# A change to a kernel

A Trainium2 kernel in raw Bass. Each change is traced through the code before it is run; then its result is given, and at the end why.

## The inputs

From the reference program:

~~~python
kernel_name = 'mk_macaron_d2_jaxref_r8_5c6e75'
~~~

The reference program's inputs, by name, type and shape:

~~~text
L0_attn_x: float32 [8, 512, 128]
L0_attn_A: float32 [32, 32]
L0_attn_Bm: float32 [32, 32]
L0_attn_C: float32 [128, 32]
L0_attn_D: float32 [128]
L0_attn_W_in: float32 [32, 128]
L0_attn_b_in: float32 [32]
L0_ffn_gate_w: float32 [8, 128]
L0_ffn_w1: float32 [8, 128, 512]
L0_ffn_b1: float32 [8, 512]
L0_ffn_w2: float32 [8, 512, 128]
L0_ffn_b2: float32 [8, 128]
L1_attn_w_qkv: float32 [128, 384]
L1_attn_w_out: float32 [128, 128]
L1_ffn_ln_gamma: float32 [128]
L1_ffn_ln_beta: float32 [128]
L1_ffn_mu: float32 [128, 16, 16]
L1_ffn_scale: float32 [1]
L1_ffn_w1: float32 [16, 128, 32]
L1_ffn_b1: float32 [16, 32]
L1_ffn_w2: float32 [16, 32, 128]
L1_ffn_b2: float32 [16, 128]
~~~

## The kernel

This version passes the check below. Parts that the changes do not touch are left out, as marked.

~~~python
from contextlib import ExitStack
import concourse.bass as bass
import numpy as np
from concourse import mybir
F32 = mybir.dt.float32
BF16 = mybir.dt.bfloat16
I32 = mybir.dt.int32
ALU = mybir.AluOpType
ACT = mybir.ActivationFunctionType
AX = mybir.AxisListType
P = 128
B, S, D = 8, 512, 128
T = B * S // P
TB = S // P
# ... lines 15 to 20 left out
ME, MS, MH = 16, 16, 32
SLOTS = ME * MS
# ... lines 23 to 67 left out
    def __init__(self, engine, sem, n=0):
        self.engine, self.sem, self.n = engine, sem, n
# ... lines 70 to 78 left out
def build(nc, a, consts, rotary, out, xhat_dram, yrow_dram, stages="fsf"):
    ctx = ExitStack()
    with ctx:
# ... lines 82 to 85 left out
        psum = ctx.enter_context(nc.psum_tensor("psum", [P, 8 * 512], F32))
        bank = [psum[:, 512 * i:512 * i + 512] for i in range(8)]
        psum_pair = [psum[:, 1024 * i + 1024:1024 * i + 2048] for i in range(2)]
        x = sb("x", [P, T, D])
        cst = sb("cst", [P, C_ALL])
        ident = cst[:, C_ID:C_ID + P]
        tri = sb("tri", [P, P], BF16)
        ones_bf = sb("ones_bf", [P, P], BF16)
        iota_bf = sb("iota_bf", [P, P], BF16)
        half_stats = sb("half_stats", [P, T, 6])
        st = sb("st", [P, 10, T])
        mean, rstd, shift_by = st[:, 0, :], st[:, 1, :], st[:, 9, :]
        xh = sb("xh", [P, 8, D])
        xT = sb("xT", [P, 2, S])
        arena = sb("arena", [P, 2 * B * S])
        arena2 = sb("arena2", [P, 10752])
        arena3 = sb("arena3", [P, 2 * TB * E_LEN])
        arena4 = sb("arena4", [P, 8192])
        def carve(area, at, shape, dt=F32):
            n = int(np.prod(shape)) * (2 if dt == BF16 else 4) // 4
            v = area[:, at:at + n]
            if dt != F32:
                v = v.bitcast(dt)
            names = "abcde"[:len(shape)]
            return v.rearrange(f"p ({' '.join(names)}) -> p {' '.join(names)}", **dict(zip(names[1:], shape[1:]))) if len(shape) > 1 else v
        w1 = arena2[:, 0:4096].rearrange("p (e f) -> p e f", e=E)
        w2 = arena2[:, 4096:8192].rearrange("p (e c d) -> p e c d", e=E, c=FC)
        b2rows = arena2[:, 10240:10752].bitcast(BF16)
        ones3 = sb("ones3", [P, P], BF16)
        BN = E * D // P
        bsplit = carve(arena4, 6100, (2, BN))
        bparts = carve(arena4, 6228, (3, BN), BF16)
        gate_b1T = sb("gate_b1T", [P, E + E * FC])
        gateT, b1T = gate_b1T[:, 0:E], gate_b1T[:, E:]
        b1_quarters = arena4[0:E * FC, 6528:6528 + P]
        gate_rows = arena4[0:E, 6400:6400 + D]
        r_log = carve(arena4, 0, (E, T))
        r_exp = carve(arena4, 256, (E, T))
        r_eq = carve(arena4, 512, (E, T))
        r_one = carve(arena4, 768, (E, T))
        r_onebf = carve(arena4, 5840, (E, T), BF16)
        r_tot = carve(arena4, 1024, (E, T))
        r_scan = carve(arena4, 1280, (E, T))
        r_t = carve(arena4, 1536, (8, T))
        r_e = sb("r_e", [P, 8, E])
        r_ti = sb("r_ti", [P, 3, T], I32)
        r_ei = sb("r_ei", [P, 2, E], I32)
        expert_cmp = carve(arena4, 5248, (ROWS, E))[0:1]
        expert_f = sb("expert_f", [1, ROWS])
        expert_of = sb("expert_of", [1, ROWS], I32)
        lane_hot = arena[:, 4096:6144].bitcast(BF16).rearrange("p (t l) -> p t l", t=T)
        tile_hot = arena[:, 6144:6144 + 3 * T * ROWS // 2].bitcast(BF16).rearrange("p (m t r) -> p m t r", m=3, t=T)
        inv = arena4[:, 5600:5600 + 2 * ROWS]
        inv_v = carve(arena4, 5700, (3, ROWS))
        gather_row = sb("gather_row", [P, ROWS], I32)
        scatter_row = sb("scatter_row", [P, ROWS], I32)
        xg = carve(arena4, 1792, (AHEAD, D))
        xgT = carve(arena4, 2560, (2, P))
        w1_tile = carve(arena4, 2816, (2, F))
        hidT = carve(arena4, 3840, (2, FC, P))
        yg = carve(arena4, 4864, (3, D))
        yback = arena[:, 0:T * D].rearrange("p (t d) -> p t d", t=T)
        win_rows = arena3[0:N, 9600:9728]
        win_z = carve(arena3, 8448, (NJ, P))
        bm_rows = carve(arena3, 9472, (NJ, N))[0:N]
        bm_diag = arena3[:, 9216:9344]
        c_rows = carve(arena3, 9344, (NJ, N))
        c_diag = carve(arena3, 7936, (NJ, D))
        b_in = sb("b_in", [P, 1])
        d_rep = arena3[:, 9728:9856]
        a_pow = carve(arena3, 6144, (LEVELS, 64 + P))
        a_powT = carve(arena3, 8960, (2, P))
        u1 = carve(arena, 0, (B, P))
        state = carve(arena, 1024, (B, P))
        mu = sb("mu", [P, SLOTS])
        mu_t = carve(arena, 0, (2, SLOTS))
        gamma = sb("gamma", [P, D])
        beta = sb("beta", [P, D])
        mscale = sb("mscale", [P, 1])
        mw1 = sb("mw1", [P, ME, MH])
        mw2 = sb("mw2", [P, MG, D])
        mb1 = sb("mb1", [P, MG])
# ... lines 168 to 173 stand in the diff
        disp = arena2[:, 4096:6144].rearrange("p (h k s) -> p h k s", h=2, k=TB)
        slot_in = carve(arena2, 10240, (2, D))
        slotT = arena2[:, 6144:8192].rearrange("p (e b s) -> p e b s", e=ME, b=B)
        hid_diag = carve(arena3, 4096, (MG, B, MG, MS))
        slot_out = arena2[:, 8192:10240].rearrange("p (h b d) -> p h b d", h=2, b=B)
        neg_c = sb("neg_c", [P, B, TB])
        neg_d = sb("neg_d", [P, B, 2])
        sum_c = sb("sum_c", [P, T])
        inv_c = sb("inv_c", [P, T])
        sum_d = sb("sum_d", [P, B, 2])
        inv_d = sb("inv_d", [P, B, 2])
        rot = sb("rot", [P, R_ALL])
        cos, sin = rot[:, R_COS:R_COS + S], rot[:, R_SIN:R_SIN + S]
        mask = rot[:, R_MQ:R_MQ + S]
        masked_scores = cst[:, C_EM:C_EM + S].bitcast(BF16).rearrange("p (i s) -> p i s", i=2)
        ident_bf = sb("ident_bf", [P, P], BF16)
        wqkv = sb("wqkv", [P, 3 * D])
        wqk = sb("wqk", [P, 2, P])
        wqk_turned = sb("wqk_turned", [P, 2, P])
        wout = sb("wout", [P, D])
        q_stack = [carve(arena, 2048 * i, (H // 2, S), BF16) for i in range(STACKS)]
        k_stack = [carve(arena2, 2048 * i, (H // 2, S), BF16) for i in range(STACKS)]
        prob_e = [carve(arena3, TB * E_LEN * i, (TB, E_LEN)) for i in range(2)]
        v_aug = [carve(arena4, 2048 * i, (TB, H, 32)) for i in range(2)]
        o_t = [carve(arena4, 4096 + 2048 * i, (TB, S)) for i in range(2)]
        raw = sb("raw", [P, 2, S])
        swapped = carve(arena2, 8192, (2, S))
        cut = sb("cut", [P, 2, 3, S], BF16)
        row_max = sb("row_max", [P, 2, TB, H])
        m_left = sb("m_left", [P, TB, 2, H // 4])
        m_cut = sb("m_cut", [P, 2, TB, 2, 3, H // 4], BF16)
        m_rows = carve(arena2, 10240, (2, S), BF16)[0:3 * H // 2]
        o_den = sb("o_den", [P, H])
        o_tok = carve(arena2, 9216, (TB, D))
        o_hd = arena2[:, 9728:9728 + S]
        attw_in, att_w = sem("attw_in"), sem("att_w")
        mixw_in, mix_set = sem("mixw_in"), [sem(f"mix_set{i}") for i in range(4)]
        x_in = [sem(f"x_in{i}") for i in range(4)]
        cst_in, w1_in, w2_in, bias_in, biasrow_in = (sem(n) for n in (
            "cst_in", "w1_in", "w2_in", "bias_in", "biasrow_in"))
        gate_in, scanw_in, a_in = sem("gate_in"), sem("scanw_in"), sem("a_in")
        bf_ready, zeroed, bias_cut, turned_w, placed_w = (sem(n) for n in (
            "bf_ready", "zeroed", "bias_cut", "turned_w", "placed_w"))
        pow_mm, pow_kept, scan_kept = sem("pow_mm"), sem("pow_kept"), sem("scan_kept")
        stored_out, rows_zeroed = sem("stored_out"), sem("rows_zeroed")
        x_done = [sem(f"x_done{i}") for i in range(len(stages) + 1)]
        def mix_loads(sp):
            if "a" in stages:
                sp.dma_start(rot[:], rotary).then_inc(attw_in, 16)
                sp.dma_start(wqkv[:], a["L1_attn_w_qkv"]).then_inc(attw_in, 16)
                sp.dma_start(wout[:], a["L1_attn_w_out"]).then_inc(attw_in, 16)
            if "m" in stages:
                sp.dma_start(mu[:], a["L1_ffn_mu"].rearrange("d e s -> d (e s)")).then_inc(mixw_in, 16)
                sp.dma_start(gamma[:], a["L1_ffn_ln_gamma"].partition_broadcast(P)).then_inc(mixw_in, 16)
                sp.dma_start(beta[:], a["L1_ffn_ln_beta"].partition_broadcast(P)).then_inc(mixw_in, 16)
                sp.dma_start(mscale[:], a["L1_ffn_scale"].partition_broadcast(P)).then_inc(mixw_in, 16)
                sp.dma_start(mw1[:], a["L1_ffn_w1"].rearrange("e d h -> d e h")).then_inc(mixw_in, 16)
                for q in range(MG):
                    sp.dma_start(mw2[MH * q:MH * q + MH], a["L1_ffn_w2"].rearrange("(g q) h d -> q h g d", q=MG)[q]).then_inc(mixw_in, 16)
                    sp.dma_start(mb1[MH * q:MH * q + MH], a["L1_ffn_b1"].rearrange("(g q) h -> q h g", q=MG)[q],
                                 allow_slow_non_contiguous=True).then_inc(mixw_in, 16)
                for e in range(ME):
                    h, r = e // 8, MS * (e % 8)
                    sp.dma_start(mb2[r:r + MS, h, :], a["L1_ffn_b2"][e].partition_broadcast(MS)).then_inc(mixw_in, 16)
        def load_sync(sp):
            xin = a["L0_attn_x"].rearrange("b (k p) d -> p (b k) d", p=P)
            for i in range(4):
                sp.dma_start(x[:, 8 * i:8 * i + 8, :], xin[:, 8 * i:8 * i + 8, :]).then_inc(x_in[i], 16)
            if "f" not in stages:
                mix_loads(sp)
                return
            sp.dma_start(bsplit[:, 0, :], a["L0_ffn_b2"].rearrange("e f -> (e f)").rearrange("(p i) -> p i", p=P)).then_inc(bias_in, 16)
        def late_loads(sp):
            sp.dma_start(w1[:], a["L0_ffn_w1"].rearrange("e d f -> d e f")).then_inc(w1_in, 16)
            sp.dma_start(w2[:], a["L0_ffn_w2"].rearrange("e (c f) d -> f e c d", f=P)).then_inc(w2_in, 16)
            sp.wait_ge(bias_cut, 1)
            sp.wait_ge(rows_zeroed, 1)
            for r in range(3):
                sp.dma_start(b2rows[r:r + 1, :], bparts[:, r, :]).then_inc(biasrow_in, 16)
            mix_loads(sp)
# ... lines 254 to 308 left out
        def setup_tensor(pe):
            pe.wait_ge(cst_in, 16)
            pe.wait_ge(gate_in, 32)
            pe.transpose(bank[0][:, 0:E], gate_rows[:], ident[0:E, 0:E])
            pe.transpose(bank[0][:, E:E + E * FC], b1_quarters[:], ident[0:E * FC, 0:E * FC]).then_inc(turned_w, 1)
        def scan_setup_tensor(pe):
            pe.wait_ge(scanw_in, 16 * (2 + 3 * NJ))
            pe.wait_ge(a_in, 16 * NJ)
            pe.transpose(bank[4][:, 0:N], win_rows[:], ident[0:N, 0:N])
            pe.transpose(bank[4][:, 128:128 + N], bm_rows[:].rearrange("m j n -> m (j n)"), ident[0:N, 0:N])
            pe.transpose(bank[4][:, 256:256 + D], c_rows[:].rearrange("m j n -> m (j n)"), ident)
            pe.transpose(bank[4][:, 384:512], a_pow[:, 0, 64:], ident).then_inc(turned_w, 1)
# ... lines 321 to 331 left out
        def slots_unit_first(dve):
            dve.wait_ge(mixw_in, MIXW)
            nc.vector.tensor_tensor(mu_t[:, 0], mu[:], mu[:], ALU.mult).then_inc(mix_set[0], 1)
        def slots_unit_tensor(pe):
            pe.wait_ge(mix_set[0], 1)
            pe.matmul(bank[7][:, 0:SLOTS], cst[:, C_ONE:C_ONE + P], mu_t[:, 0], start=True, stop=True).then_inc(mix_set[1], 1)
            pe.wait_ge(mix_set[2], 1)
        def slots_unit_scalar(act):
            act.wait_ge(mix_set[1], 1)
            nc.scalar.activation(mu_t[:, 1], bank[7][:, 0:SLOTS], ACT.Sqrt).then_inc(mix_set[2], 1)
        def slots_unit_last(dve, chain):
# ... lines 343 to 345 left out
            nc.vector.tensor_tensor(mu[:], mu[:], mu_t[:, 1], ALU.mult).then_inc(mix_set[3], 1)
# ... lines 347 to 408 left out
        def normalise_vector(dve, n, s, at, g, stored=None, stored_at=None):
# ... lines 410 to 419 left out
        def normalise_scalar(act, n, s, at, stored=None, stored_at=None):
            def tiles(g):
# ... lines 422 to 430 left out
                for h in range(2):
                    act.wait_ge(s["turned"], at["turned"] + GT * g + TB * h + TB)
                    nc.scalar.copy(xT[:, h, :], bank[h][:]).then_inc(s["xT_ready"], 1)
# ... lines 434 to 438 left out
        FFN_COUNTS = dict(v=0, normed=BY_SCALAR, normed_v=BY_VECTOR, turned=T, xT_ready=B, gated=B, log_ready=1, exp_ready=1,
# ... lines 440 to 446 left out
        def ffn(n):
# ... lines 448 to 606 left out
            def tensor(pe):
                if n == stages.index("f"):
                    pe.wait_ge(placed_w, 1)
                for i in range(GROUPS):
                    for h in range(2):
                        for k in range(TB):
                            wait_normed(pe, s, at, GT * i + TB * h + k)
                            pe.transpose(bank[h][:, k * P:k * P + P], xh[:, 4 * h + k, :], ident).then_inc(s["turned"], 1)
                    for h in range(2):
                        pe.wait_ge(s["xT_ready"], at["xT_ready"] + 2 * i + h + 1)
                        for k in range(TB):
                            last = pe.matmul(bank[2][:, (8 * i + 4 * h + k) * E:(8 * i + 4 * h + k + 1) * E], xT[:, h, k * P:k * P + P],
# ... lines 619 to 641 left out
                def turn_in(j, k, have):
                    pe.wait_ge(gathered[k % AHEAD], at["gathered"][k % AHEAD] + have)
                    pe.transpose(bank[k % 2][:, 0:P], xg[:, k % AHEAD, :], ident).then_inc(s["g_turned"], 1)
# ... lines 645 to 689 left out
                    gather(j)
                for j in range(ROWS):
                    if j + AHEAD < ROWS:
                        gather(j + AHEAD)
                    pool.wait_ge(s["y_ready"], at["y_ready"] + j + 1)
                    pool.indirect_dma_start(yrow_dram, bass.IndirectOffsetOnAxis(scatter_row[:, j:j + 1], 0), yg[:, j % 3, :], None,
                                            bounds_check=T * P - 1, oob_is_err=False).then_inc(scattered[j % 3], 16)
            return dict(sync=sync, vector=vector, scalar=scalar, tensor=tensor, gpsimd=gpsimd)
        def scan(n):
            s = {k: sem(f"s{n}_{k}") for k in (
                "normed normed_v turned xT_ready u_mm u_kept ub_mm level_mm level_done d_added y_mm").split()}
            at = dict.fromkeys(s, 0)
            after_finish[n] = lambda dve, g: normalise_vector(dve, n, s, at, g)
            def vector(dve):
                for g in range(2):
                    dve.wait_ge(s["ub_mm"], g + 1)
                    nc.vector.tensor_copy(half(state, g), bank[4 + g][:]).then_inc(s["level_done"], 1)
                for l in range(LEVELS):
                    for g in range(2):
                        dve.wait_ge(s["level_mm"], 2 * l + g + 1)
                        dve.wait_ge(s["level_done"], 2 * l + g + 1)
                        nc.vector.tensor_tensor(half(state, g), half(state, g), bank[6 + g][:], ALU.add).then_inc(s["level_done"], 1)
                for b in range(B):
                    dve.wait_ge(s["y_mm"], b + 1)
                    dve.wait_ge(s["d_added"], b + 1)
                    tiles = x[:, TB * b:TB * b + TB, :].rearrange("p t d -> p (t d)")
                    nc.vector.tensor_tensor(tiles, tiles, bank[4 + b % 4][:], ALU.add).then_inc(x_done[n + 1], TB)
                    if b % 2:
                        stats_after(dve, n + 1, b // 2)
            def half(v, g):
                return v[:, 4 * g:4 * g + 4, :].rearrange("p b c -> p (b c)")
            def gpsimd(pool):
                pool.wait_ge(scanw_in, 16 * (2 + 3 * NJ))
                for b in range(B):
                    wait_normed(pool, s, at, TB * b + TB - 1)
                    tiles = x[:, TB * b:TB * b + TB, :]
                    pool.tensor_tensor(tiles, tiles, d_rep[:].unsqueeze(1).to_broadcast([P, TB, D]), ALU.add).then_inc(s["d_added"], 1)
            def scalar(act):
                normalise_scalar(act, n, s, at)
                act.wait_ge(scanw_in, 16 * (2 + 3 * NJ))
                for g in range(2):
                    act.wait_ge(s["u_mm"], 4 * g + 4)
                    nc.scalar.activation(half(u1, g), bank[2 + g][:], ACT.Identity, bias=b_in[:, 0:1]).then_inc(s["u_kept"], 1)
            def tensor(pe):
                for g in range(2):
                    for i in range(2):
                        for h in range(2):
                            for k in range(TB):
                                wait_normed(pe, s, at, 16 * g + 8 * i + 4 * h + k)
                                pe.transpose(bank[h][:, k * P:k * P + P], xh[:, 4 * h + k, :], ident).then_inc(s["turned"], 1)
                        for h in range(2):
                            pe.wait_ge(s["xT_ready"], 4 * g + 2 * i + h + 1)
                            for k in range(TB):
                                last = pe.matmul(bank[2 + g][:, (2 * i + h) * P:(2 * i + h + 1) * P], win_z[:, k, :],
                                                 xT[:, h, k * P:k * P + P], start=(k == 0), stop=(k == TB - 1))
                            last.then_inc(s["u_mm"], 1)
                for g in range(2):
                    pe.wait_ge(s["u_kept"], g + 1)
                    pe.matmul(bank[4 + g][:], bm_diag[:], half(u1, g), start=True, stop=True).then_inc(s["ub_mm"], 1)
                for l in range(LEVELS):
                    step = 1 << l
                    for g in range(2):
                        pe.wait_ge(s["level_done"], 2 * l + g + 1)
                        to = bank[6 + g][:].rearrange("p (b c) -> p b c", b=4)
                        h = state[:, 4 * g:4 * g + 4, :]
                        if step < P:
                            pe.matmul(to[:, :, step:], a_pow[:, l, 64:], h[:, :, 0:P - step], start=True, stop=True)
                            last = pe.matmul(to[:, :, 0:step], a_pow[:, l, 32:160], h[:, :, P - step:], start=True, stop=True)
                        else:
                            shift = N * step // P
                            last = pe.matmul(to, a_pow[:, l, 64 - shift:192 - shift], h, start=True, stop=True)
                        last.then_inc(s["level_mm"], 1)
                for b in range(B):
                    if b == 0:
                        pe.wait_ge(s["level_done"], 2 * LEVELS + 1)
                    if b == 3:
                        pe.wait_ge(s["level_done"], 2 * LEVELS + 2)
                    if b >= 4:
                        pe.wait_ge(x_done[n + 1], TB * (b - 3))
                    pe.matmul(bank[4 + b % 4][:], state[:, b, :], c_diag[:].rearrange("p j d -> p (j d)"), start=True, stop=True).then_inc(s["y_mm"], 1)
# ... lines 770 to 776 stand in the diff
        mix_sems = {k: sem(f"m_{k}") for k in MIX_COUNTS}
        def mix(n):
            s, at = mix_sems, {k: v * stages[:n].count("m") for k, v in MIX_COUNTS.items()}
            def centre_vector(dve, g):
                dve.wait_ge(ready_sem, GROUPS * n + g + 1)
                for t in range(GT * g + BY_ACT, GT * g + GT):
                    nc.vector.tensor_scalar(xn[:, t, :], x[:, t, :], mean[:, t:t + 1], rstd[:, t:t + 1],
                                            ALU.subtract, ALU.mult).then_inc(s["centered_v"], 1)
            after_finish[n] = centre_vector
            def vector(dve):
                chain = Chain(dve, s["v"], chains["m"])
                if early < 0 and n == stages.index("m"):
                    slots_unit_first(dve)
                    slots_unit_last(dve, chain)
                for b in range(B):
                    dve.wait_ge(s["scaled"], at["scaled"] + b + 1)
                    tiles = xn[:, TB * b:TB * b + TB, :]
                    nc.vector.tensor_tensor(tiles, tiles, beta[:].unsqueeze(1).to_broadcast([P, TB, D]), ALU.add).then_inc(s["xn"], 1)
                norm, unit = st[:, 3, :], st[:, 4, :]
                for half in range(2):
                    c = slice(T // 2 * half, T // 2 * half + T // 2)
                    dve.wait_ge(s["norm_sqrt"], at["norm_sqrt"] + half + 1)
                    chain(nc.vector.tensor_scalar(norm[:, c], st[:, 2, c], 1e-12, None, ALU.max))
                    chain(nc.vector.reciprocal(unit[:, c], norm[:, c]))
                    nc.vector.tensor_scalar(unit[:, c], unit[:, c], mscale[:, 0:1], None, ALU.mult).then_inc(s["unit_ready"], 1)
                def max_c(b):
                    for j in range(2):
# ... lines 804 to 809 stand in the diff
                        nc.vector.tensor_reduce(neg_d[:, bass.ds(b, 1), j:j + 1], bank[4 + j][:], AX.X, ALU.max, negate=True).then_inc(s["max_d"], 1)
                def keep_c(b):
                    dve.wait_ge(s["turn_c1"], at["turn_c1"] + b + 1)
                    nc.vector.tensor_copy(combT[:, 1, bass.ds(b, 1), :], bank[7][:]).then_inc(s["kept_c1"], 1)
                def keep_d(b, h):
                    dve.wait_ge(s["turn_d1"], at["turn_d1"] + b + 1)
                    nc.vector.tensor_copy(disp[:, h, 2:4, :].rearrange("p k s -> p (k s)"), bank[7][:]).then_inc(s["kept_d1"], 1)
                    nc.vector.reciprocal(inv_d[:, bass.ds(b, 1), :], sum_d[:, bass.ds(b, 1), :]).then_inc(s["weights"], 1)
                def keep_in(b):
                    dve.wait_ge(s["in_mm"], at["in_mm"] + b + 1)
                    dve.wait_ge(s["weights"], at["weights"] + b + 1)
                    for j in range(2):
                        nc.vector.tensor_scalar(slot_in[:, j, :], bank[1][:, j * D:j * D + D], inv_d[:, bass.ds(b, 1), j:j + 1], None,
                                                ALU.mult).then_inc(s["in_kept"], 1)
# ... lines 824 to 833 stand in the diff
                    step(2 * i + 1, 1)
                    step(2 * i + 2, 0)
                keep_c(7)
                keep_d(7, 1)
                keep_in(7)
                chain(nc.vector.reciprocal(inv_c[:], sum_c[:]))
                chain(nc.vector.tensor_scalar(inv_c[:], inv_c[:], 0.5, None, ALU.mult))
                chains["m"] = chain.n
                if n + 1 == stages.index("a"):
                    dve.wait_ge(attw_in, 48)
                    nc.vector.tensor_copy(ident_bf[:], ident)
                    for m in range(2):
                        w = wqkv[:, m * D:m * D + D].rearrange("p (a h d) -> p a d h", a=2, d=DH)
                        for half in range(2):
                            nc.vector.tensor_copy(wqk[:, m, :].rearrange("p (a d h) -> p a d h", a=2, d=DH)[:, half], w[:, half])
                            turned = wqk_turned[:, m, :].rearrange("p (a d h) -> p a d h", a=2, d=DH)[:, half]
                            nc.vector.tensor_copy(turned[:, 0:DH // 2], w[:, half, DH // 2:])
                            last = nc.vector.tensor_copy(turned[:, DH // 2:], w[:, half, 0:DH // 2])
                    last.then_inc(att_w, 1)
                for h in range(2):
                    for j in range(2):
                        dve.wait_ge(s["out_mm"], at["out_mm"] + 2 * h + j + 1)
                        nc.vector.tensor_tensor(slot_out[:, h, 4 * j:4 * j + 4, :], bank[2 + 2 * h + j][:].rearrange("p (b d) -> p b d", b=4),
                                                mb2[:, h, :].unsqueeze(1).to_broadcast([P, 4, D]), ALU.add).then_inc(s["out_kept"], 1)
                for b in range(B):
                    dve.wait_ge(s["y_mm"], at["y_mm"] + b + 1)
                    for k in range(TB):
                        t = TB * b + k
                        nc.vector.scalar_tensor_tensor(x[:, t, :], bank[Y_BANK[b % 4]][:, k * D:k * D + D], inv_c[:, t:t + 1], x[:, t, :],
                                                       ALU.mult, ALU.add).then_inc(x_done[n + 1], 1)
                    if b % 2:
                        stats_after(dve, n + 1, b // 2)
            Y_BANK = (6, 0, 1, 4)
            def gpsimd(pool):
                pool.wait_ge(mixw_in, MIXW)
                for b in range(B):
                    if b % 2 == 0:
                        pool.wait_ge(s["centered"], at["centered"] + BY_ACT * (b // 2) + TB)
                    else:
                        pool.wait_ge(s["centered"], at["centered"] + BY_ACT * (b // 2 + 1))
                        pool.wait_ge(s["centered_v"], at["centered_v"] + (GT - BY_ACT) * (b // 2 + 1))
                    tiles = xn[:, TB * b:TB * b + TB, :]
                    pool.tensor_tensor(tiles, tiles, gamma[:].unsqueeze(1).to_broadcast([P, TB, D]), ALU.mult).then_inc(s["scaled"], 1)
                def units(b):
                    pool.wait_ge(s["unit_ready"], at["unit_ready"] + b // (B // 2) + 1)
                    h = b % 2
                    tiles = slice(TB * b, TB * b + TB)
                    if b >= 2:
                        pool.wait_ge(s["turned"], at["turned"] + TB * (b - 1))
                    pool.tensor_tensor(xh[:, TB * h:TB * h + TB, :], xn[:, tiles, :], st[:, 4, tiles].unsqueeze(2).to_broadcast([P, TB, D]),
                                       ALU.mult).then_inc(s["unit"], 1)
                for b in range(B):
                    units(b)
                pool.memset(hid_diag[:], 0.0).then_inc(s["cleared"], 1)
            def scalar(act):
                def centre(g):
                    act.wait_ge(ready_sem, GROUPS * n + g + 1)
                    for t in range(GT * g, GT * g + BY_ACT):
                        nc.scalar.activation(xn[:, t, :], x[:, t, :], ACT.Identity, bias=shift_by[:, t:t + 1],
                                             scale=rstd[:, t:t + 1]).then_inc(s["centered"], 1)
                def squares(half):
                    for t in range(T // 2 * half, T // 2 * half + T // 2):
                        if t % TB == 0:
                            act.wait_ge(s["xn"], at["xn"] + t // TB + 1)
                        if t >= GT:
                            act.wait_ge(s["squared"], at["squared"] + t - GT + 1)
                        nc.scalar.activation(square[:, t % GT, :], xn[:, t, :], ACT.Square, accum_out=st[:, 5, t:t + 1]).then_inc(s["squared"], 1)
                    act.wait_ge(s["squared"], at["squared"] + T // 2 * half + T // 2)
                    c = slice(T // 2 * half, T // 2 * half + T // 2)
                    nc.scalar.activation(st[:, 2, c], st[:, 5, c], ACT.Sqrt).then_inc(s["norm_sqrt"], 1)
                def copy_xT(b, h):
                    act.wait_ge(s["turned"], at["turned"] + TB * b + TB)
                    nc.scalar.copy(xT[:, h, :], bank[0][:]).then_inc(s["xT_ready"], 1)
                def exp_c(b, h):
                    for k in range(TB):
                        t = bass.ds(TB * b + k, 1)
                        act.wait_ge(s["max_c"], at["max_c"] + 2 * b + k // 2 + 1)
                        nc.scalar.activation(comb[:, h, k, :], bank[2 + k // 2][:, SLOTS * (k % 2):SLOTS * (k % 2) + SLOTS], ACT.Exp,
                                             bias=neg_c[:, bass.ds(b, 1), k:k + 1], accum_out=sum_c[:, t]).then_inc(s["exp_c"], 1)
                def exp_d(b, h):
                    for j in range(2):
                        act.wait_ge(s["max_d"], at["max_d"] + 2 * b + j + 1)
                        nc.scalar.activation(disp_s[:, h, j, :], bank[4 + j][:], ACT.Exp, bias=neg_d[:, bass.ds(b, 1), j:j + 1],
                                             accum_out=sum_d[:, bass.ds(b, 1), j:j + 1]).then_inc(s["exp_d"], 1)
                def keep_c(b):
                    act.wait_ge(s["turn_c0"], at["turn_c0"] + b + 1)
                    nc.scalar.copy(combT[:, 0, bass.ds(b, 1), :], bank[6][:]).then_inc(s["kept_c0"], 1)
                def keep_d(b, h):
                    act.wait_ge(s["turn_d0"], at["turn_d0"] + b + 1)
                    nc.scalar.copy(disp[:, h, 0:2, :].rearrange("p k s -> p (k s)"), bank[6][:]).then_inc(s["kept_d0"], 1)
                def keep_slots(b):
                    act.wait_ge(s["in_turned"], at["in_turned"] + b + 1)
                    nc.scalar.copy(slotT[:, :, bass.ds(b, 1), :], bank[1][:, SLOTS:].rearrange("p (e s) -> p e s", e=ME)).then_inc(s["slotT"], 1)
                def step(b, h):
                    copy_xT(b + 1, 1 - h)
                    if later(b):
                        keep_slots(b - 1)
                    keep_c(b)
                    exp_c(b + 1, 1 - h)
                    keep_d(b, h)
                    exp_d(b + 1, 1 - h)
                stats_root(act, n, 0)
                for g in range(1, GROUPS):
                    stats_root(act, n, g)
                    centre(g - 1)
                centre(GROUPS - 1)
                if early < 0 and n == stages.index("m"):
                    slots_unit_scalar(act)
                squares(0)
                copy_xT(0, 0)
                squares(1)
                exp_c(0, 0)
                exp_d(0, 0)
                step(0, 0)
                for i in range(3):
                    step(2 * i + 1, 1)
                    step(2 * i + 2, 0)
                keep_slots(6)
                keep_c(7)
                keep_d(7, 1)
                keep_slots(7)
                act.wait_ge(s["cleared"], at["cleared"] + 1)
                for g in range(MG):
                    act.wait_ge(s["h_mm"], at["h_mm"] + g + 1)
                    for q in range(MG):
                        r = slice(MH * q, MH * q + MH)
                        nc.scalar.activation(hid_diag[r, g, :, q, :], bank[g % 2][r, 0:P].rearrange("p (b s) -> p b s", b=B), ACT.Gelu,
                                             bias=mb1[r, g:g + 1]).then_inc(s["h_gelu"], 1)
            def tensor(pe):
                if early < 0 and n == stages.index("m"):
                    slots_unit_tensor(pe)
                if n == stages.index("m"):
                    pe.wait_ge(mix_set[3], 1)
                def turn_tokens(b, h):
                    if later(b):
                        pe.wait_ge(s["xT_ready"], at["xT_ready"] + b)
                    pe.wait_ge(s["unit"], at["unit"] + b + 1)
                    for k in range(TB):
                        pe.transpose(bank[0][:, k * P:k * P + P], xh[:, TB * h + k, :], ident).then_inc(s["turned"], 1)
                def logits_c(b, h):
# ... lines 974 to 979 stand in the diff
                        if k % 2:
                            last.then_inc(s["logit_c"], 1)
                def logits_d(b, h):
# ... lines 983 to 989 stand in the diff
                        if later(b):
                            pe.wait_ge(s[f"kept_d{j}"], at[f"kept_d{j}"] + b)
                        for k in range(TB):
                            last = pe.transpose(bank[6 + j][:, k * P:k * P + P], comb[:, h, k, j * P:j * P + P], ident)
                        last.then_inc(s[f"turn_c{j}"], 1)
                def turn_d(b, h):
                    pe.wait_ge(s["exp_d"], at["exp_d"] + 2 * b + 2)
                    for m in range(2):
                        pe.wait_ge(s[f"kept_c{m}"], at[f"kept_c{m}"] + b + 1)
                        for k in range(2):
                            for j in range(2):
                                c = SLOTS * k + P * j
                                last = pe.transpose(bank[6 + m][:, c:c + P], disp_s[:, h, j, (2 * m + k) * P:(2 * m + k + 1) * P], ident)
                        last.then_inc(s[f"turn_d{m}"], 1)
                def slots_in(b, h):
                    for m in range(2):
                        pe.wait_ge(s[f"kept_d{m}"], at[f"kept_d{m}"] + b + 1)
                    for j in range(2):
                        for k in range(TB):
                            last = pe.matmul(bank[1][:, j * D:j * D + D], disp[:, h, k, j * P:j * P + P], xn[:, bass.ds(TB * b + k, 1), :],
                                             start=(k == 0), stop=(k == TB - 1))
                    last.then_inc(s["in_mm"], 1)
                def turn_slots(b):
                    pe.wait_ge(s["in_kept"], at["in_kept"] + 2 * b + 2)
                    if later(b):
                        pe.wait_ge(s["slotT"], at["slotT"] + b)
                    for j in range(2):
                        last = pe.transpose(bank[1][:, SLOTS + j * P:SLOTS + j * P + P], slot_in[:, j, :], ident)
                    last.then_inc(s["in_turned"], 1)
                def step(b, h):
                    turn_tokens(b + 1, 1 - h)
                    if later(b):
                        turn_slots(b - 1)
                    turn_c(b, h)
                    logits_c(b + 1, 1 - h)
                    turn_d(b, h)
                    logits_d(b + 1, 1 - h)
                    slots_in(b, h)
                turn_tokens(0, 0)
                logits_c(0, 0)
                logits_d(0, 0)
                step(0, 0)
                step(1, 1)
                step(2, 0)
                for i in range(1, 3):
                    step(2 * i + 1, 1)
                    step(2 * i + 2, 0)
                turn_slots(6)
                turn_c(7, 1)
                turn_d(7, 1)
                slots_in(7, 1)
                turn_slots(7)
                pe.wait_ge(s["slotT"], at["slotT"] + B)
                pe.wait_ge(mixw_in, MIXW)
                for g in range(MG):
                    if g >= 2:
                        pe.wait_ge(s["h_gelu"], at["h_gelu"] + MG * (g - 1))
                    for q in range(MG):
                        last = pe.matmul(bank[g % 2][MH * q:MH * q + MH, 0:P], mw1[:, MG * g + q, :],
                                         slotT[:, MG * g + q].rearrange("p b s -> p (b s)"), start=True, stop=True)
                    last.then_inc(s["h_mm"], 1)
                for h in range(2):
                    pe.wait_ge(s["h_gelu"], at["h_gelu"] + MG * (2 * h + 2))
                    for j in range(2):
                        for b in range(4 * j, 4 * j + 4):
                            for g in (2 * h, 2 * h + 1):
                                r = 64 * (g % 2)
                                last = pe.matmul(bank[2 + 2 * h + j][r:r + 64, (b % 4) * D:(b % 4) * D + D],
                                                 hid_diag[:, g, b].rearrange("p q s -> p (q s)"), mw2[:, g, :], start=True, stop=True)
                        last.then_inc(s["out_mm"], 1)
                pe.wait_ge(s["out_kept"], at["out_kept"] + 4)
                for b in range(B):
                    if b >= 4:
                        pe.wait_ge(x_done[n + 1], TB * (b - 3))
                    for k in range(TB):
                        for j in range(2):
                            last = pe.matmul(bank[Y_BANK[b % 4]][:, k * D:k * D + D], combT[:, j, b, k * P:k * P + P], slot_out[:, j, b, :],
                                             start=(j == 0), stop=(j == 1))
                    last.then_inc(s["y_mm"], 1)
            return dict(sync=lambda sp: None, vector=vector, scalar=scalar, tensor=tensor, gpsimd=gpsimd)
        def attention(n):
# ... lines 1071 to 1126 left out
            def tensor(pe):
                pe.wait_ge(att_w, 1)
                def job(step, b, m):
# ... lines 1130 to 1136 left out
                    if step == "xt":
                        for k in range(TB):
                            pe.wait_ge(s["normed"], TB * b + k + 1)
                            last = pe.transpose(to[:, k * P:k * P + P], xh[:, 4 * (b % 2) + k, :], ident)
                    elif step[0] in "ps":
                        w = wqk if step[0] == "p" else wqk_turned
                        last = pe.matmul(to[:], w[:, int(step[1]), :], xT[:, b % 2, :], start=True, stop=True)
                    elif step == "v":
                        for k in range(TB):
                            last = pe.matmul(to[:, k * P:k * P + P], xT[:, b % 2, k * P:k * P + P], wqkv[:, 2 * D:], start=True, stop=True)
# ... lines 1147 to 1152 left out
                    elif step[0] == "n":
                        pe.wait_ge(s["sums_read"], TB * (b + 1))
                        k = int(step[1])
                        for g in range(TB):
                            last = pe.transpose(to[:, g * P:g * P + P], o_t[b % 2][:, g, k * P:k * P + P], ident)
                    elif step == "to":
                        for k in range(TB):
                            last = pe.transpose(to[:, k * P:k * P + P], o_tok[:, k, :], ident)
# ... lines 1161 to 1319 left out
            def scalar(act):
# ... lines 1321 to 1336 left out
                def job(step, b, m):
                    if step == "xt":
                        act.wait_ge(s["misc_mm"], m + 1)
                        nc.scalar.copy(xT[:, b % 2, :], bank[misc_bank(m)][:]).then_inc(s["misc_read"], 1)
# ... lines 1341 to 1550 left out
~~~

## The check

Each version is built for the chip and then run in the instruction-level simulator with its race detector on. The run must end, and the outputs must be finite and agree with the reference within bounds. A version can fail by a data race, a semaphore race, a deadlock, NaN or inf, wrong values, a read of memory that it has not written, or a refusal by the build. The simulator fills memory that was never written with NaN and refuses most reads of bytes that still belong to an earlier tile.

## Change 1, to the kernel above

~~~diff
--- before.py
+++ after.py
@@ -168,6 +168,7 @@
         mb2 = sb("mb2", [P, 2, D])
         xn = carve(arena3, 0, (T, D))
         square = carve(arena4, 0, (8, D))
+        logits = carve(arena4, 1024, (2, TB, SLOTS))
         comb = arena2[:, 0:2048].rearrange("p (h k s) -> p h k s", h=2, k=TB)
         disp_s = arena2[:, 2048:4096].rearrange("p (h j t) -> p h j t", h=2, j=2)
         combT = arena[:].rearrange("p (h b t) -> p h b t", h=2, b=B)
@@ -770,7 +771,7 @@
             return dict(sync=lambda sp: None, vector=vector, scalar=scalar, tensor=tensor, gpsimd=gpsimd)
         BY_ACT = 6
         MIX_COUNTS = dict(v=0, centered=GROUPS * BY_ACT, centered_v=GROUPS * (GT - BY_ACT), scaled=B, xn=B, squared=T, norm_sqrt=2, unit_ready=2, unit=B, turned=T,
-                          xT_ready=B, logit_c=2 * B, logit_d=2 * B, max_c=2 * B, max_d=2 * B, exp_c=T, exp_d=2 * B,
+                          xT_ready=B, logit_c=2 * B, logit_d=2 * B, logit_kept=2 * B, max_c=2 * B, max_d=2 * B, exp_c=T, exp_d=2 * B,
                           turn_c0=B, turn_c1=B, turn_d0=B, turn_d1=B, kept_c0=B, kept_c1=B, kept_d0=B, kept_d1=B,
                           in_mm=B, in_kept=2 * B, in_turned=B, slotT=B, h_mm=MG, h_gelu=MG * MG, out_mm=4, out_kept=4,
                           y_mm=B, weights=B, cleared=1)
@@ -804,6 +805,11 @@
                         dve.wait_ge(s["logit_c"], at["logit_c"] + 2 * b + j + 1)
                         nc.vector.tensor_reduce(neg_c[:, bass.ds(b, 1), 2 * j:2 * j + 2], bank[2 + j][:].rearrange("p (k s) -> p k s", k=2),
                                                 AX.X, ALU.max, negate=True).then_inc(s["max_c"], 1)
+                def keep_logits(b):
+                    for j in range(2):
+                        if b >= 2:
+                            dve.wait_ge(s["logit_d"], at["logit_d"] + 2 * b - 2)
+                        nc.vector.tensor_copy(logits[:, b % 2, 2 * j:2 * j + 2, :].rearrange("p k s -> p (k s)"), bank[2 + j][:]).then_inc(s["logit_kept"], 1)
                 def max_d(b):
                     for j in range(2):
                         dve.wait_ge(s["logit_d"], at["logit_d"] + 2 * b + j + 1)
@@ -824,10 +830,12 @@
                 def step(b, h):
                     keep_c(b)
                     max_c(b + 1)
+                    keep_logits(b + 1)
                     keep_d(b, h)
                     max_d(b + 1)
                     keep_in(b)
                 max_c(0)
+                keep_logits(0)
                 max_d(0)
                 step(0, 0)
                 for i in range(3):
@@ -974,6 +982,7 @@
                     pe.wait_ge(s["xT_ready"], at["xT_ready"] + b + 1)
                     if later(b):
                         pe.wait_ge(s["exp_c"], at["exp_c"] + TB * b)
+                        pe.wait_ge(s["logit_kept"], at["logit_kept"] + 2 * b)
                     for k in range(TB):
                         last = pe.matmul(bank[2 + k // 2][:, SLOTS * (k % 2):SLOTS * (k % 2) + SLOTS], xT[:, h, k * P:k * P + P], mu[:],
                                          start=True, stop=True)
@@ -983,7 +992,11 @@
                     if later(b):
                         pe.wait_ge(s["exp_d"], at["exp_d"] + 2 * b)
                     for j in range(2):
-                        pe.matmul(bank[4 + j][:], mu[:, j * P:j * P + P], xT[:, h, :], start=True, stop=True).then_inc(s["logit_d"], 1)
+                        for k in range(TB):
+                            if j == 0 and k % 2 == 0:
+                                pe.wait_ge(s["logit_kept"], at["logit_kept"] + 2 * b + k // 2 + 1)
+                            last = pe.transpose(bank[4 + j][:, k * P:k * P + P], logits[:, h, k, j * P:j * P + P], ident)
+                        last.then_inc(s["logit_d"], 1)
                 def turn_c(b, h):
                     pe.wait_ge(s["exp_c"], at["exp_c"] + TB * b + TB)
                     for j in range(2):
~~~

### Trace

1. The diff, in order.
 - Hunk 1 adds `logits = carve(arena4, 1024, (2, TB, SLOTS))`, fp32.
 - Hunk 2 adds the count `logit_kept=2 * B`, which also creates a semaphore in `mix_sems`.
 - Hunk 3 adds the DVE function `keep_logits(b)`: banks 2 and 3 are copied into `logits[:, b % 2]`, with a wait on `logit_d` and an increment of `logit_kept`.
 - Hunk 4 calls it after `max_c(b + 1)` in `step`, and after `max_c(0)` in the prologue.
 - Hunk 5 adds a PE wait on `logit_kept` in `logits_c`.
 - Hunk 6 replaces each `logits_d` matmul into bank 4 + j by four transposes of `logits`.

2. Space and shape. TB = 512/128 = 4 and SLOTS = 256, so `logits` takes 2·4·256 = 2048 words, `arena4[1024:3072]`, inside 8192. `square` is `carve(arena4, 0, (8, D))`, words 0 to 1023. Does the new buffer touch it? No, since it begins at 1024. `xn` lies in arena3 0:4096, `comb` and `disp` in arena2, and `combT` in arena. The allocation does not grow.

3. Values. `logits_c` computes `xT[:, h, k*P:...]`.T @ `mu`, so partitions are the tokens of tile k and columns are slots. Bank 2 + k//2 holds tile k at column 256·(k%2). The copy with j = 0 fills `logits[:, b%2, 0:2]`, and j = 1 fills 2:4, each 512 columns. The transpose of `logits[:, h, k, j*P:j*P+P]` gives slots j·128 onward on partitions and the tokens of tile k on columns k·128. The old `mu[:, j*P:...]`.T @ `xT` gave the same layout. The operands are SBUF fp32 with a 128×128 `ident`, the output is fp32 PSUM, and four blocks of 128 fill one bank. Is the accumulation state a concern? Each block is a complete transpose and nothing is added to it later, so no partial sum is at risk.

4. The index h. `logits_d(0, 0)` reads half 0, which `keep_logits(0)` wrote. `step(0, 0)` calls `logits_d(1, 1)` and reads half 1. `step(1, 1)` calls `logits_d(2, 0)`. `step(6, 0)` calls `logits_d(7, 1)`. In each case h equals b % 2, so writer and reader agree.

5. RAW on `logits`. For b = 0 the PE waits for `logit_kept` 1 before k = 0 and 2 before k = 2. For b = 3 the values are 7 and 8, and for b = 7 they are 15 and 16. Only the DVE increments, two per b, 16 in all, matching `2 * B`. The j = 1 transposes follow the j = 0 waits on the same queue. This closes at `pe.wait_ge(s["logit_kept"], at["logit_kept"] + 2 * b + k // 2 + 1)`.

6. WAR on `logits`. `keep_logits(2)` overwrites half 0 after `logit_d` ≥ 2, which means both increments of b = 0. `keep_logits(7)` waits for 12, the total after b = 5. The increments are on the last transpose of each j, and the Trainium skill states that TensorE matmuls complete in program order. The count therefore covers all readers.

7. WAR on banks 2 and 3. `logits_c(b)` overwrites them after `exp_c` ≥ 4b and now `logit_kept` ≥ 2b. For b = 1 that is 4 and 2, so ACT and DVE have both finished b = 0. For b = 7 it is 28 and 14. The body of `later` is not printed. If it is true for b ≥ 1 this closes; its use before `keep_slots(b - 1)`, which the prologue cannot have for b = 0, agrees.

8. Deadlock. PE in `step(0, 0)` runs turn_c(0), logits_c(1), turn_d(0), logits_d(1). DVE runs keep_c(0), max_c(1), keep_logits(1), keep_d(0), max_d(1). `logits_c(1)` needs `logit_kept` 2 from the DVE prologue. `keep_logits(1)` has no wait of its own beyond what `max_c(1)` had. `logits_d(1)` needs it, and it stands ahead of keep_d(0) in the queue. In `step(6, 0)`, keep_logits(7) needs `logit_d` 12, issued in step(4, 0) by PE. No cycle appears.

9. Does `keep_logits(b)` read banks 2 and 3 after they are written? `max_c(b)` has waited for both `logit_c` counts on the same engine, so yes for RAW.

10. Who else reads these banks at that moment? ACT in `exp_c(b)` waits only for `act.wait_ge(s["max_c"], at["max_c"] + 2 * b + k // 2 + 1)` and then reads `bank[2 + k // 2]` for `ACT.Exp`. For b = 0 the first max increment, value 1, releases ACT onto bank 2 for k = 0 and 1. DVE goes on to reduce bank 3 and then, with no wait for b < 2, issues the copy of bank 2. At `max_c` 2, ACT may read bank 3 for k = 2 and 3, while DVE copies bank 3 second. No line has `keep_logits` wait for `exp_c`, and none has `exp_c` wait for `logit_kept`.

11. Can the times overlap? A 512-element fp32 PSUM operation on DVE runs at about one element per cycle at 0.96 GHz, so each takes over 530 ns. The ACT exponentials of 256 columns with a pointer bias take near 490 ns each, two per bank. ACT is on bank 2 for nearly 1 µs after the first max, and the bank 2 copy starts about 600 ns after it. ACT then reads bank 3 while the bank 3 copy runs. For b ≥ 1, ACT has keep_c(b−1) before its exp, and the timing shifts, but nothing orders the pair.

12. Do two reads matter? The Trainium skill's PSUM page says two engines on the same bank and quadrant at once raise `PSUM_COLLISION`, ScalarE read with VectorE read included. Both operands here span all 128 partitions. Before the change the only DVE reader of banks 2 and 3 in this phase was `max_c`, which the `max_c` semaphore ordered ahead of ACT. Bank 1 is similarly kept apart: keep_in(b) comes before turn_slots(b), which comes before keep_slots(b). The new copy breaks that exclusivity.

13. Banks 4 and 5. `logits_d(b)` waits `exp_d` ≥ 2b, so ACT is finished with them, and its max_d waits make DVE finished too. The transposes of j = 1 go to bank 5 while DVE reads bank 4. This closes.

14. Later users of arena4. `v_aug` covers words 0 to 4095 and so overlaps `logits`. In the mix, pool finishes `units(7)` once `turned` reaches 24, then clears `hid_diag`, and may enter attention while `logits` for b = 5 to 7 are still needed. Whether attention's pool code writes `v_aug` there is in left-out lines. This stays open and is not counted as shown.

15. Weighing. Values, counts, halves and queue order all close. The fault visible in printed lines is the unordered DVE copy against ACT's `exp_c` on banks 2 and 3, first met at b = 0. Whether the detector reports two reads as a bank conflict is the doubt. The unseen `v_aug` writers point to the same class. The forecast is a data race by PSUM bank conflict.

Verdict before the run: it fails with a data race (chance of passing: 39 in 100).

### Result

The version failed with a data race.

~~~text
PsumBankConflict: PSUM bank conflict (core 0): Activation READ(psum) and the earlier DVE READ(psum) both use PSUM bank 2, partitions 0-31, and nothing orders them: the earlier instruction is DVE instruction #888 and engine Activation is only synchronized with DVE instructions through #886.
Prior Instruction I-9063 : DVE TensorCopy out=[dt.float32@arena4_set+1024:[[8192, 128], [1, 512]]] in=[dt.float32@psum_set+1024:[[4096, 128], [1, 512]]]  update:S[m_logit_kept]++1
Current Instruction I-2996 : ACT Activation wait:S[m_max_c]>=1 out=[dt.float32@arena2_set:[[10752, 128], [1, 256]], dt.float32@sum_c_set:[[32, 128], [1, 1]]] in=[dt.float32@psum_set+1024:[[4096, 128], [1, 256]], dt.float32@neg_c_set:[[32, 128], [1, 1]], 1, 0] func=ActivationFunctionType.Exp  update:S[m_exp_c]++1
~~~

## Trying a fix

Step 10 names it: at bank 2, ACT's Exp waits only for `m_max_c` ≥ 1, covering DVE through #886, not TensorCopy #888. `exp_c` must also wait for `logit_kept`. Step 14's overlap likely carries a related hazard, so `logits` moves off `v_aug`.

~~~diff
--- before.py
+++ after.py
@@ -169,5 +169,5 @@
         xn = carve(arena3, 0, (T, D))
         square = carve(arena4, 0, (8, D))
-        logits = carve(arena4, 1024, (2, TB, SLOTS))
+        logits = carve(arena4, 6144, (2, TB, SLOTS))
         comb = arena2[:, 0:2048].rearrange("p (h k s) -> p h k s", h=2, k=TB)
         disp_s = arena2[:, 2048:4096].rearrange("p (h j t) -> p h j t", h=2, j=2)
@@ -917,4 +917,5 @@
                         t = bass.ds(TB * b + k, 1)
                         act.wait_ge(s["max_c"], at["max_c"] + 2 * b + k // 2 + 1)
+                        act.wait_ge(s["logit_kept"], at["logit_kept"] + 2 * b + k // 2 + 1)
                         nc.scalar.activation(comb[:, h, k, :], bank[2 + k // 2][:, SLOTS * (k % 2):SLOTS * (k % 2) + SLOTS], ACT.Exp,
                                              bias=neg_c[:, bass.ds(b, 1), k:k + 1], accum_out=sum_c[:, t]).then_inc(s["exp_c"], 1)
~~~

Each bank's copy now ends before ACT reads that bank. DVE needs no `exp_c(b)` result to reach `keep_logits(b)`, so no cycle appears. The buffer fills words 6144 to 8191 exactly and leaves `v_aug` alone, but it shares words with `o_t[1]` and the early bias and gate buffers. Their writers in attention likely follow PE results. An unseen user of those words is the main risk; a pass is likely. Chance of passing: 87 in 100.

The patched version passed the check.

The run confirms that the added wait orders the pair; it was not run on a chip. The patch cures the fault, and ACT gives up reading bank 2 while DVE reduces bank 3. The older `max_c` wait in `exp_c` is now redundant. Moving `logits` to word 6144 rests on a guess at left-out lines: no run tested it alone or reported a hazard at word 1024. No other printed place needs mending.

## Why change 1 failed

The Trainium skill's PSUM page gives the deciding rule: two engines may not access one bank and quadrant at once, and a ScalarE read against a VectorE read counts. Before the change, the only DVE read of these banks in this phase was the reduce, ordered by the `max_c` wait.

A chip would be harmed if the reads overlap: the page reports `PSUM_COLLISION`, status 1004 and mostly wrong data for colliding readers. Not run on a chip.

The trace in hindsight. The forecast before the run was right. Step 10 decided it, and step 12 supplied the read-against-read rule.

Step 11's durations are estimates, and the report needs only the missing order. Step 2 tested `logits` against `square` alone in arena4; `r_tot`, `r_scan`, `r_t`, `xg`, `xgT` and `w1_tile` also share words with it at its first placement.

Step 7 rests on the unprinted `later`. Step 14's `v_aug` extent rests on the unprinted `H`, and its writers are in left-out lines. The patched version moves `logits` away, so its pass does not settle whether the first placement was a hazard.

The first result settles step 15's doubt: two reads are reported.

To carry over. When a change adds a second read of a PSUM bank on one engine, check that it is ordered, either way round, against every other engine's access to the same bank and quadrant; a semaphore raised by the first read does not cover the second, and two reads at once still conflict.
